# A change to a kernel

A Trainium2 kernel in raw Bass. Each change is traced through the code before it is run; then its result is given, and at the end why.

## The inputs

From the reference program:

~~~python
kernel_name = 'mk_gnn_resnorm_d4_gnn_r8_9f2984'
~~~

The reference program's inputs, by name, type and shape:

~~~text
x: float32 [6250, 64]
src: int32 [200000]
dst: int32 [200000]
edge_attr_16: float32 [200000, 16]
edge_attr_64: float32 [200000, 64]
edge_weight1: float32 [200000, 1]
L0_gnn_u: float32 [1, 64]
L0_gnn_W1: float32 [64, 256]
L0_gnn_b1: float32 [256]
L0_gnn_W2: float32 [256, 64]
L0_gnn_b2: float32 [64]
L1_gnn_u: float32 [16, 1]
L1_gnn_W1: float32 [257, 128]
L1_gnn_b1: float32 [128]
L1_gnn_W2: float32 [128, 64]
L1_gnn_b2: float32 [64]
L1_gnn_gamma: float32 [64]
L1_gnn_beta: float32 [64]
L2_gnn_W1: float32 [128, 64]
L2_gnn_b1: float32 [64]
L2_gnn_W2: float32 [64, 64]
L2_gnn_b2: float32 [64]
L2_gnn_Wg: float32 [64, 64]
L2_gnn_bg: float32 [64]
L3_gnn_W_l: float32 [64, 64]
L3_gnn_b_l: float32 [64]
L3_gnn_W_r: float32 [64, 64]
L3_gnn_b_r: float32 [64]
L3_gnn_W_e: float32 [16, 64]
L3_gnn_att: float32 [4, 16]
L3_gnn_bias: float32 [64]
L3_gnn_gamma: float32 [64]
L3_gnn_beta: float32 [64]
~~~

## The kernel

This version passes the check below. Parts that the changes do not touch are left out, as marked.

~~~python
import itertools
import numpy as np
import concourse.bass as bass
from concourse import mybir
from contextlib import ExitStack
F32 = mybir.dt.float32
I32 = mybir.dt.int32
BF16 = mybir.dt.bfloat16
ALU = mybir.AluOpType
ACT = mybir.ActivationFunctionType
AX = mybir.AxisListType
ds = bass.ds
P = 128
N = 6250
E = 200000
D = 64
H = E // 2
# ... lines 18 to 20 left out
W = 512
C = 4
NG = H // W
TAIL = H - NG * W
AHEAD = 4
LAG = 3
UNROLL = 4
SEARCH_ROWS, SEARCH_KEYS = 35, 65
SR, SC = 64, E // 64
# ... lines 30 to 34 left out
HEADS, HC, ED = 4, 16, 16
LOGN = 18
SF = (1 << LOGN) // P
# ... lines 38 to 40 left out
class Stage(ExitStack):
# ... lines 42 to 44 left out
    def __exit__(self, *what):
        if self.sems and what[0] is None:
# ... lines 47 to 49 left out
class Group:
    def __init__(self, it, base, unroll=UNROLL):
        self.it, self.base, self.unroll = it, base, unroll
        self.n = base if it is None else it * unroll + base
        self.row = self.n * W
        self.w = TAIL if it is None and base == NG else W
        self.p = self.w // C
        self.zero = it is None and base == 0
        self.last = it is None and base == NG
        self.late = it is None and base + LAG > NG
    def slot(self, slots):
        return self.base % slots
    def turn(self, slots):
        return self.base // slots if self.it is None else self.it * (self.unroll // slots) + self.base // slots
def run_ticks(eng, a, b, steps, settled=LAG + AHEAD, unroll=UNROLL):
    def tick(t):
        for lag, step in steps:
            if 0 <= t - lag <= NG:
                step(Group(None, t - lag))
    end = min(b, NG)
    count = max(end - max(a, settled), 0) // unroll
    if count < 2:
        count, end = 0, b
    for t in range(a, end - count * unroll):
        tick(t)
    if count:
        with eng.Fori(0, count) as i:
            it = eng.snap(i)
            for t in range(end - count * unroll, end - (count - 1) * unroll):
                for lag, step in steps:
                    step(Group(it, t - lag, unroll))
        for t in range(end, b):
            tick(t)
def each_group(eng, *steps):
    run_ticks(eng, 0, NG + 1 + max(lag for lag, _ in steps), steps)
def wait_from(eng, sem, value):
    if not isinstance(value, int) or value > 0:
        eng.wait_ge(sem, value)
def snapped(eng, value):
    return value if isinstance(value, int) else eng.snap(value)
def by_edge(table, h, row, width):
    half = table[h * H:(h + 1) * H, :][ds(row, width), :]
    return half.rearrange("(p c) f -> p c f", c=C)
def interleaved(table, row, width):
    return table[ds(row, width), :].rearrange("(p k) f -> p (k f)", k=2 * C)
def both_halves(table, row, width):
    rows = table.rearrange("(h r) f -> r h f", h=2)[ds(row, width), :, :]
    return rows.rearrange("(p c) h f -> p h c f", c=C)
def index_loads(table, ix):
    for h in range(2):
# ... lines 100 to 105 stand in the diff
    return bank[0:q, :].rearrange("q (c p) -> q p c", c=C)[:, 0:g.p, :]
def turn_to_features(nc, bank, by_edges, g, ident, q=P):
    for cc in range(C):
        mm = nc.tensor.transpose(bank[0:q, cc * P:cc * P + g.p], by_edges[0:g.p, cc, :, :].rearrange("p h f -> p (h f)"), ident[0:g.p, 0:g.p])
    return mm
def turn_in_order(nc, bank, by_edges, g, ident):
    for cc in range(C):
        mm = nc.tensor.transpose(by_place(bank, g)[:, :, cc], by_edges[0:g.p, cc, :, :].rearrange("p h f -> p (h f)"), ident[0:g.p, 0:g.p])
    return mm
def turn_to_edges(nc, bank, t, g, ident):
    for cc in range(C):
        mm = nc.tensor.transpose(bank[0:g.p, cc, :], by_place(t, g)[:, :, cc], ident[:, :])
    return mm
def build(nc, x, src, dst, ea16, ea64, ew, w0a, b0a, w0b, b0b, u1, w1a, b1a, w1b, b1b, g1, be1,
          w2a, b2a, w2b, b2b, w2g, b2g, wl, bl, wr, br, we, att, bias3, g3, be3, out):
    ctx = ExitStack()
    with ctx:
        def dram(name, shape, dt):
            return nc.dram_tensor(name, shape, dt, kind="Internal").ap()
        t1 = dram("t1", [E, 2 * D], F32)
        t2 = dram("t2", [E, D], F32)
        t3 = dram("t3", [E, T3], F32)
        tops = dram("tops", [2 * HEADS, H], F32)
        start2 = dram("start2", [E, D], F32)
        start3 = dram("start3", [E, D], F32)
        wsum = dram("wsum", [E, 1], F32)
        srcs_all, dsts_all = (dram(n, [P * SF, 1], I32) for n in ("srcs_all", "dsts_all"))
        srcs, dsts = srcs_all[0:E, :], dsts_all[0:E, :]
# ... lines 134 to 136 left out
        marks = dram("marks", [2, 2, 2, H], BF16)
# ... lines 138 to 140 left out
        def sb(c, name, shape, dt=F32):
            return c.enter_context(nc.sbuf_tensor(f"{name}_{next(serial)}", shape, dt))
        def ps(c, name, shape, dt=F32):
            return c.enter_context(nc.psum_tensor(f"{name}_{next(serial)}", shape, dt))
        def sem(c, name):
            c.sems.append(nc.alloc_semaphore(f"{name}_{next(serial)}"))
            return c.sems[-1]
        X = sb(ctx, "X", [P, NJ, D])
        ident = sb(ctx, "ident", [P, P])
# ... lines 150 to 154 left out
        ix3, ix4 = (sb(ctx, n, [P, NG + 1, 2, C], I32) for n in ("ix3", "ix4"))
        order = [{k: sb(ctx, f"{k}{o}", [P, NJ], dt) for k, dt in
                  (("first", I32), ("last", I32), ("span", F32), ("cnt", F32))} for o in range(2)]
        with Stage(nc) as c:
# ... lines 159 to 163 left out
            with Stage(nc) as cc:
                setup(nc, sb, ps, sem, x, src, dst, X, ident, nid, valid, sel2, si, di, flip,
                      Marks(nc, sb, ps, sem, cc, 0, dst, marks, ident, ew, wsum), ends)
            marks_1 = Marks(nc, sb, ps, sem, c, 1, srcs, marks, ident)
            sort_and_edge_sums(nc, sb, ps, sem, si, di, flip, srcs_all, dsts_all, ends, ends_1, marks_1, blank, src, ix4,
                               ea64, marks, t1, wsum, wn, ident, sel2)
        node_chain(nc, sb, ps, sem, X, order[0], order[1], srcs, nid, ident, prime, t1, (w2a[D:2 * D, :], w2a[0:D, :]), None, tabg[0], tabo[0], start2, tuple(index_loads(dsts, ix3)),
                   (wn, w0a, b0a, w0b, b0b, u1, w1a, b1a, w1b, b1b, g1, be1))
        edges_3(nc, sb, ps, sem, ix3, marks, tabg[0], start2, prime, start3, t2, ident, b2a, w2b, b2b, w2g, b2g)
        node_chain(nc, sb, ps, sem, X, order[1], order[0], dst, nid, ident, prime, t2, (wl, wr), (bl, br), tabg[1], tabo[1], start3)
        lasts = sb(ctx, "lasts", [P, NJ, T3])
        edges_4(nc, sb, ps, sem, ix4, ea16, marks, tabg[1], start3, prime, t3, tops, lasts, ident, sel2, we, att)
        finish_4(nc, sb, ps, sem, X, order[0], t3, tops, lasts, ident, valid, bias3, g3, be3, out)
def node_rows(flat):
    cut = FULLP // 16 * 16
    for a, b in ((0, cut), (cut, FULLP)):
        yield slice(a, b), NJ, flat[a * NJ:b * NJ, :].rearrange("(p j) f -> p j f", j=NJ)
    yield slice(FULLP, FULLP + 1), LASTJ, flat[FULLP * NJ:N, :].rearrange("(p j) f -> p j f", j=LASTJ)
ROW = LOGN - 7
def network():
    for k in range(1, LOGN + 1):
        if k >= ROW:
            yield "sign", k
        if k > ROW:
            yield "turn", k
            for j in range(k - 1, ROW - 1, -1):
                yield "step", k, j - ROW
# ... lines 191 to 201 left out
def setup(nc, sb, ps, sem, x, src, dst, X, ident, nid, valid, sel2, si, di, flip, marks, ends):
    with Stage(nc) as c:
# ... lines 204 to 210 left out
        with nc.Block() as block:
            @block.sync
            def _(sp):
# ... lines 214 to 217 left out
                for t, k in ((si, src), (di, dst)):
                    for part, rows in sort_rows(k):
                        sp.dma_start(t[part, 0:rows.shape[1]], rows).then_inc(pairs_in, 16)
# ... lines 221 to 227 left out
            def _(pool):
                nc.gpsimd.memset(zerop[:, :], 0.0).then_inc(made, 1)
                nc.gpsimd.memset(ones2[:, :], 1.0).then_inc(made, 1)
                nc.gpsimd.iota(nodei[:, :], pattern=[[1, NJ]], base=0, channel_multiplier=NJ).then_inc(made, 1)
                nc.gpsimd.iota(parti[:, :], pattern=[[0, 1]], base=0, channel_multiplier=1).then_inc(made, 1)
# ... lines 233 to 241 left out
            def _(dve):
# ... lines 243 to 251 left out
                for k in range(ROW, LOGN):
                    at = k - ROW + 1
# ... lines 254 to 263 left out
            def _(pe):
                pe.wait_ge(made, 5)
                marks.turn(pe)
def sort_rows(flat):
    full, rest = E // SF, E % SF
# ... lines 269 to 282 left out
def sort_and_edge_sums(nc, sb, ps, sem, si, di, flip, srcs, dsts, ends, ends_1, marks_1, blank, src, ix4, ea64, marks, t1, wsum, wn, ident, sel2):
    steps = list(network())
# ... lines 285 to 290 left out
    with Stage(nc) as c:
# ... lines 292 to 294 left out
        mk = [sb(c, f"mk{i}", [2, 2, W], BF16) for i in range(AHEAD)]
        feat = [sb(c, f"feat{i}", [P, W]) for i in range(2)]
        run = [[sb(c, f"run{k}{i}", [P, W]) for i in range(2)] for k in range(2)]
# ... lines 298 to 303 left out
        ea_in = [sem(c, f"ea_in{i}") for i in range(AHEAD)]
        stored = [sem(c, f"stored{i}") for i in range(2)]
        turned, spread, feats, summed, maxed, rowed, drained = (
            sem(c, n) for n in ("turned", "spread", "feats", "summed", "maxed", "rowed", "drained"))
# ... lines 308 to 320 left out
        with nc.Block() as block:
            @block.sync
            def _(sp):
                def load(g):
                    s, row = g.slot(AHEAD), snapped(sp, g.row)
                    wait_from(sp, spread, g.n - AHEAD + 1)
                    for h in range(2):
                        sp.dma_start(ea[s][0:g.p, :, h, :], by_edge(ea64, h, row, g.w)).then_inc(ea_in[s], 16)
                    sp.dma_start(mk[s][:, :, 0:g.w], marks[0][:, :, ds(row, g.w)]).then_inc(ea_in[s], 16)
                index_rows = list(index_loads(src, ix4))
                sp.wait_ge(blank.cleared, 1)
                for n in range(NG + 1):
                    if n % 16 == 8 and index_rows:
                        to, rows_in = index_rows.pop(0)
                        sp.dma_start(to, rows_in).then_inc(indexed, 16)
# ... lines 336 to 343 left out
            def _(pool):
# ... lines 345 to 363 left out
            def _(dve):
# ... lines 365 to 383 left out
                for i, what in enumerate(steps):
# ... lines 385 to 388 left out
                    else:
                        dve.wait_ge(step, done)
                        if what[0] == "sign":
                            at = what[1] - ROW
                            nc.vector.tensor_scalar(then[:, :], now[:, :], flip[:, at:at + 1], None, ALU.mult).then_inc(step, 1)
# ... lines 394 to 433 left out
            def _(pe):
# ... lines 435 to 456 left out
                def turn_keys(t):
                    pe.wait_ge(step, TURNS[t])
                    now, _ = keys_at(t)
# ... lines 460 to 468 left out
            def _(act):
# ... lines 470 to 482 left out
                def keys_back(t):
                    _, then = keys_at(t)
# ... lines 485 to 491 left out
class Marks:
    def __init__(self, nc, sb, ps, sem, c, o, key, marks, ident, ew=None, wsum=None):
        self.nc, self.o, self.flat, self.marks, self.ident, self.ew, self.wsum = nc, o, key.rearrange("e o -> (e o)"), marks, ident, ew, wsum
# ... lines 495 to 507 left out
    def load(self, sp):
        rows = self.flat.rearrange("(p f) -> p f", f=SC)
        sp.dma_start(self.edge[:, 1:SC + 1], rows).then_inc(self.edges_in, 16)
        with self.nc.allow_non_contiguous_dma(reason="one key of each row"):
            sp.dma_start(self.edge[1:SR, 0:1], rows[0:SR - 1, SC - 1:SC]).then_inc(self.edges_in, 16)
        if self.ew is not None:
            sp.dma_start(self.wt[:, :], self.ew.rearrange("(p f) o -> p (f o)", f=SC)).then_inc(self.w_in, 16)
# ... lines 515 to 549 left out
    def turn(self, pe):
        nc = self.nc
        pe.wait_ge(self.carries, 2)
        nc.tensor.matmul(self.pe1[:, 0:SR], self.wrun[:, SC - 1:SC], self.ident[0:SR, 0:SR], start=True, stop=True)
        nc.tensor.matmul(self.pe1[:, SR:2 * SR], self.wprod[:, SC - 1:SC], self.ident[0:SR, 0:SR], start=True, stop=True).then_inc(self.cturn, 1)
        pe.wait_ge(self.cback, 2)
        nc.tensor.matmul(self.pe2[:, :], self.cscan[:, 0:SR], self.ident[0:1, 0:1], start=True, stop=True).then_inc(self.cturn, 1)
class Ends:
    def __init__(self, nc, sb, ps, sem, c, key, info, nid, rowlast, lent=None):
# ... lines 559 to 567 left out
        self.below1, self.below2, self.below3, self.row, self.upto, self.before = (
            sb(c, n, [P, NJ]) for n in ("below1", "below2", "below3", "row", "upto", "before"))
# ... lines 570 to 572 left out
        self.tops_in, self.lows, self.prefill, self.rows_in, self.keys_in, self.v, self.shifted = (
            sem(c, n) for n in ("tops_in", "lows", "prefill", "rows_in", "keys_in", "v", "shifted"))
    def load(self, sp):
        flat = self.key.rearrange("e o -> (e o)")
        block_last = flat.rearrange("(q s) -> q s", s=KT * KC)[:, KT * KC - 1:KT * KC].rearrange("q o -> o q")
        with self.nc.allow_non_contiguous_dma(reason="the last key of each block"):
            sp.dma_start(self.top[:, 0:KT], block_last.to_broadcast((P, KT))).then_inc(self.tops_in, 16)
            sp.dma_start(self.low[:, :], flat.rearrange("(q r s) -> q r s", r=KT, s=KC)[:, :, KC - 1]).then_inc(self.lows, 16)
# ... lines 581 to 655 left out
        nc.vector.tensor_scalar(info["first"][:, :], self.f1[:, :], float(NONE), None, ALU.add).then_inc(self.v, 1)
        nc.vector.tensor_scalar(info["last"][:, :], self.l2[:, :], float(NONE), None, ALU.add).then_inc(self.v, 1)
class SortedEnds(Ends):
# ... lines 659 to 661 left out
        self.last = sb(c, "last", [P, SF // SORTED_KEYS], I32)
# ... lines 663 to 670 left out
    def load(self, pool):
        pool.wait_ge(self.lows, 32)
        pool.dma_start(self.top[:, 0:SORTED_BLOCKS], self.blocklast[0:SORTED_BLOCKS, :].rearrange("b o -> o b").to_broadcast((P, SORTED_BLOCKS))).then_inc(self.tops_in, 16)
# ... lines 674 to 722 left out
        self.nc, self.zeros = nc, sb(c, "zeros", [P, self.width])
        self.flat = table.rearrange("r f -> (r f)").rearrange("(p n) -> p n", p=P)
# ... lines 725 to 739 left out
def node_chain(nc, sb, ps, sem, X, info, info_next, key, nid, ident, prime, source, weights, biases, tabg, tabo, start, indices=(), mlp=None):
    width = 2 * D if mlp else D
    FEW = 13 if mlp else 0
    NU = len(UNITS)
    with Stage(nc) as c:
# ... lines 745 to 747 left out
        keyi, feature, at, place = (sb(c, n, [P, 1], I32) for n in ("keyi", "feature", "at", "place"))
# ... lines 749 to 754 left out
        cleared, small_in, weights_in, chain, ready, indexed = (sem(c, n) for n in ("cleared", "small_in", "weights_in", "chain", "ready", "indexed"))
        rows_in = [sem(c, f"rows_in{u}") for u in range(NU)]
# ... lines 757 to 786 left out
        with nc.Block() as block:
            @block.sync
            def _(sp):
                sp.dma_start(carry[:, :], source[H - 1:H, :].to_broadcast((P, width))).then_inc(small_in, 16)
                sp.dma_start(keyi[:, :], key[H:H + 1, :].to_broadcast((P, 1))).then_inc(small_in, 16)
                if mlp:
                    sp.dma_start(W1[:, :], w0a).then_inc(weights_in, 16)
                    sp.dma_start(W2[:, :, :], w0b.rearrange("(q p) f -> p q f", q=2)).then_inc(weights_in, 16)
                    with nc.allow_non_contiguous_dma(reason="biases by partition"):
                        sp.dma_start(B1[:, :], b0a.rearrange("(q p) -> p q", q=2)).then_inc(weights_in, 16)
                        sp.dma_start(C1[:, :], column_of(b1a)).then_inc(weights_in, 16)
                        sp.dma_start(VU[:, :], w1a[4 * D:4 * D + 1, :].rearrange("o f -> f o")).then_inc(weights_in, 16)
                    sp.dma_start(UB[:, :], u1[0:1, 0:1].to_broadcast((P, 1))).then_inc(weights_in, 16)
                    with nc.allow_non_contiguous_dma(reason="biases by partition"):
                        sp.dma_start(B2[:, :], column_of(b0b)).then_inc(weights_in, 16)
                        sp.dma_start(C2[:, :], column_of(b1b)).then_inc(weights_in, 16)
                    sp.dma_start(V1a[:, :], w1a[D:3 * D, :]).then_inc(weights_in, 16)
                    sp.dma_start(V1b[0:D, :], w1a[0:D, :]).then_inc(weights_in, 16)
                    sp.dma_start(V1b[D:P, :], w1a[3 * D:4 * D, :]).then_inc(weights_in, 16)
                    sp.dma_start(V2[:, :], w1b).then_inc(weights_in, 16)
                    sp.dma_start(GA[:, :], row_of(g1)).then_inc(weights_in, 16)
                    sp.dma_start(BE[:, :], row_of(be1)).then_inc(weights_in, 16)
# ... lines 809 to 812 left out
                for to, index_rows in indices:
                    sp.dma_start(to, index_rows).then_inc(indexed, 16)
# ... lines 815 to 822 left out
            def _(pool):
                nc.gpsimd.iota(feature[:, :], pattern=[[0, 1]], base=0, channel_multiplier=1).then_inc(placed, 1)
                pool.wait_ge(cleared, 1)
                for u, (a, k) in enumerate(UNITS):
                    for j in range(a, a + k):
                        nc.gpsimd.indirect_dma_start(G[:, j, :], None, source, bass.IndirectOffsetOnAxis(ap=info["last"][:, j:j + 1], axis=0),
                                                     bounds_check=E - 1, oob_is_err=False).then_inc(rows_in[u], 16)
                for u, (a, k) in enumerate(UNITS):
                    pool.wait_ge(rowed, u + 1)
                    for j in range(a, a + k):
                        nc.gpsimd.indirect_dma_start(start, bass.IndirectOffsetOnAxis(ap=info_next["first"][:, j:j + 1], axis=0), rows[:, j, D:2 * D], None,
                                                     bounds_check=E - 1, oob_is_err=False).then_inc(firsts, 16)
# ... lines 835 to 839 left out
            def _(pe):
                def turn(kind, u, columns, rows_of):
                    n, (a, k) = turn_no[kind, u], UNITS[u]
                    wait_from(pe, copies, n - 1)
                    for j in range(k):
                        mm = nc.tensor.transpose(p_turn[n % 2][0:rows_of, j * P:(j + 1) * P], columns(j), ident[:, :])
                    mm.then_inc(turns, 1)
# ... lines 847 to 905 left out
                if mlp:
                    pe.wait_ge(weights_in, 16 * 14)
# ... lines 908 to 917 left out
            def _(act):
                def copy(kind, u, to, rows_of):
                    n, (a, k) = turn_no[kind, u], UNITS[u]
                    act.wait_ge(turns, n + 1)
                    nc.scalar.activation(to[0:rows_of, 0:k * P], p_turn[n % 2][0:rows_of, 0:k * P], ACT.Copy).then_inc(copies, 1)
# ... lines 923 to 985 left out
                if mlp:
                    act.wait_ge(weights_in, 16 * 14)
# ... lines 988 to 995 left out
            def _(dve):
# ... lines 997 to 1043 left out
                def combine(u):
                    a, k = UNITS[u]
                    dve.wait_ge(rows_in[u], 16 * k)
# ... lines 1047 to 1049 left out
                def centre_1(u):
# ... lines 1051 to 1058 left out
                    link(nc.vector.tensor_tensor(v[1][:, 0:k, :], v[0][:, 0:k, :], GA[:, :].unsqueeze(1).to_broadcast((P, k, D)), ALU.mult))
                    link(nc.vector.tensor_tensor(v[0][:, 0:k, :], v[1][:, 0:k, :], BE[:, :].unsqueeze(1).to_broadcast((P, k, D)), ALU.add))
# ... lines 1061 to 1064 left out
                def pooled(u):
                    a, k = UNITS[u]
                    dve.wait_ge(rows_in[u], 16 * k)
# ... lines 1068 to 1080 left out
                def biased_rows(u):
                    a, k = UNITS[u]
                    dve.wait_ge(tabbed, u + 1)
                    nc.vector.tensor_tensor(rows[:, a:a + k, :], p_tab[:, 0:k, :], BIAS[:, :].unsqueeze(1).to_broadcast((P, k, 2 * D)), ALU.add).then_inc(rowed, 1)
                nc.vector.memset(G[:, :, :], 0.0).then_inc(cleared, 1)
                link(nc.vector.memset(eps[:, :], EPS))
                if mlp:
# ... lines 1088 to 1097 left out
                    dve.wait_ge(weights_in, 16 * 14)
# ... lines 1099 to 1105 left out
                    nc.vector.tensor_copy(s_sum[:, 0:1], reset[:, 0:1]).then_inc(ready, 1)
                link(nc.vector.tensor_scalar(atleast[:, :], info["cnt"][:, :], 1.0, None, ALU.max))
                link(nc.vector.reciprocal(per[:, :], atleast[:, :]))
                dve.wait_ge(small_in, 64 + 32 * bool(biases))
                dve.wait_ge(placed, 1)
                nc.vector.tensor_scalar(at[:, :], keyi[:, :], 6, None, ALU.logical_shift_left).then_inc(placed, 1)
                nc.vector.tensor_scalar(feature[:, :], feature[:, :], D - 1, None, ALU.bitwise_and).then_inc(placed, 1)
                dve.wait_ge(placed, 3)
                nc.vector.tensor_tensor(place[:, :], at[:, :], feature[:, :], ALU.bitwise_or).then_inc(placed, 1)
                link(nc.vector.tensor_tensor(SC[:, :, :], per_node(info["span"]), per_feature(carry[:, 0:D]), ALU.mult))
                if mlp:
                    link(nc.vector.tensor_tensor(MC[:, :, :], per_node(reset), per_feature(carry[:, D:2 * D]), ALU.add))
                for t in TICKS:
                    if mlp:
                        due(t, (5, open_0), (6, spread_0), (12, spread_1), (FEW + 1, spread_2), (7, scale_0), (5, centre_0), (FEW + 2, scale_2), (13, centre_1), (7, combine))
                        if t > 1:
                            due(t, (0, z_0))
# ... lines 1123 to 1151 stand in the diff
                sp.wait_ge(zeroed, 2)
                for h in range(2):
                    at = slice(h * D, (h + 1) * D)
                    for t, w in ((W2, w2b), (WG, w2g)):
                        sp.dma_start(t[at, at], w).then_inc(weights_in, 16)
# ... lines 1157 to 1174 stand in the diff
                    s = g.slot(AHEAD)
                    wait_from(pool, turned_got, g.n - AHEAD + 1)
                    for cc in range(C):
                        for h in range(2):
                            nc.gpsimd.indirect_dma_start(got[s][0:g.p, cc, h, :], None, tabg,
                                                         bass.IndirectOffsetOnAxis(ap=ix[0:g.p, g.n, h, cc:cc + 1], axis=0)).then_inc(got_in[s], 16)
                for n in range(NG + 1):
                    gather(Group(None, n))
            @block.tensor
            def _(pe):
                pe.wait_ge(weights_in, 160)
                nc.tensor.transpose(p_gate[:, 0:P], W2[:, :], ident[:, :]).then_inc(folds, 1)
                pe.wait_ge(folded, 1)
                nc.tensor.matmul(p_inter[0][:, 0:P], W2T[:, :], WG[:, :], start=True, stop=True)
                nc.tensor.matmul(p_inter[1][:, 0:1], WG[:, :], B2[:, :], start=True, stop=True).then_inc(folds, 1)
                pe.wait_ge(folded, 3)
                def interact(g):
                    s = g.slot(2)
                    pe.wait_ge(relued, g.n + 1)
                    wait_from(pe, summed, g.n - 1)
                    nc.tensor.matmul(p_inter[s][:, 0:g.w], W2[:, :], hid[s][:, 0:g.w], start=True, stop=True).then_inc(mixed, 1)
                    wait_from(pe, gates, g.n)
                    nc.tensor.matmul(p_gate[:, 0:g.w], WF[:, :], hid[s][:, 0:g.w], start=True, stop=True).then_inc(scored, 1)
                def turn_back(g):
                    s = g.slot(2)
                    pe.wait_ge(summed, g.n + 1)
# ... lines 1201 to 1210 stand in the diff
                    wait_from(pe, added, g.n - 1)
                    turn_in_order(nc, p_got[g.slot(2)], got[s], g, ident).then_inc(turned_got, 1)
                each(pe, (3, interact), (5, turn_back), (0, first_rows), (1, gathered_rows))
            @block.scalar
            def _(act):
                act.wait_ge(weights_in, 160)
                def gates_of(g):
                    s = g.slot(2)
                    act.wait_ge(scored, g.n + 1)
                    wait_from(act, products, g.n - 1)
                    nc.scalar.activation(gate[s][:, 0:g.w], p_gate[:, 0:g.w], ACT.Sigmoid, bias=BF[:, 0:1]).then_inc(gates, 1)
                def to_rows(g):
                    s = g.slot(2)
                    act.wait_ge(rowed, g.n + 1)
                    wait_from(act, stored[s], 16 * g.turn(2))
                    nc.scalar.activation(rows[s][0:g.p, :, :, :].rearrange("p h c f -> p c h f"),
                                         p_out[0:g.p, :, :].rearrange("p c (h f) -> p c h f", h=2), ACT.Copy).then_inc(drained, 1)
                    act.wait_ge(drained, g.n + 1)
                    act.dma_start(both_halves(t2, g.row, g.w), rows[s][0:g.p, :, :, :].rearrange("p h c f -> p h (c f)")).then_inc(stored[s], 16)
# ... lines 1230 to 1234 left out
                act.wait_ge(folded, 3)
                each(act, (3, gates_of), (5, to_rows), (1, relu))
                for s in range(2):
                    act.wait_ge(stored[s], 16 * ((NG + 2 - s) // 2))
            @block.vector
            def _(dve):
                nc.vector.memset(W2[:, :], 0.0).then_inc(zeroed, 1)
                nc.vector.memset(WG[:, :], 0.0).then_inc(zeroed, 1)
                nc.vector.memset(zeros[:, :], 0.0).then_inc(blank, 1)
                dve.wait_ge(folds, 1)
                nc.vector.tensor_copy(W2T[:, :], p_gate[:, 0:P]).then_inc(folded, 1)
                dve.wait_ge(folds, 2)
                nc.vector.tensor_copy(WF[:, :], p_inter[0][:, 0:P]).then_inc(folded, 1)
                nc.vector.tensor_tensor(BF[:, :], p_inter[1][:, 0:1], BG[:, :], ALU.add).then_inc(folded, 1)
                def multiply(g):
                    s = g.slot(2)
                    dve.wait_ge(gates, g.n + 1)
                    dve.wait_ge(mixed, g.n + 1)
# ... lines 1253 to 1271 stand in the diff
                    dve.wait_ge(owned, g.n + 1)
                    dve.wait_ge(turned_got, g.n + 1)
                    wait_from(dve, relued, g.n - 1)
                    nc.vector.tensor_tensor(pre[s][:, 0:g.w], own[s][:, 0:g.w], p_got[s][:, 0:g.w], ALU.add).then_inc(added, 1)
                each(dve, (4, multiply), (4, accumulate), (0, spread), (1, add))
def edges_4(nc, sb, ps, sem, ix, ea16, marks, tabg, start, prime, t3, tops, lasts, ident, sel2, we, att):
    R = 2 * HEADS
    with Stage(nc) as c:
        WE, AT = sb(c, "WE", [2 * ED, P]), sb(c, "AT", [P, P])
        AV = sb(c, "AV", [P, 1])
        blocks = [sb(c, f"blocks{i}", [P, P]) for i in range(3)]
        first, got = ([sb(c, f"{n}{i}", [P, C, 2, D]) for i in range(AHEAD)] for n in ("first", "got"))
        ea = [sb(c, f"ea{i}", [P, C, 2, ED]) for i in range(AHEAD)]
        mk = [sb(c, f"mk{i}", [P, W], BF16) for i in range(AHEAD)]
        rs = [sb(c, f"rs{i}", [2, W], BF16) for i in range(AHEAD)]
        own, fifth, act_in, logit, expo, decay, run, den = (
            [sb(c, f"{n}{i}", [P, W]) for i in range(2)] for n in ("own", "fifth", "act_in", "logit", "expo", "decay", "run", "den"))
        theirs = [sb(c, f"theirs{i}", [P, W]) for i in range(4)]
        eat = [sb(c, f"eat{i}", [2 * ED, W]) for i in range(2)]
        top = [sb(c, f"top{i}", [P, 1 + W]) for i in range(2)]
        rows = [sb(c, f"rows{i}", [P, 2, C, T3]) for i in range(2)]
        p_first, p_got, p_reset, p_small, p_pre, p_out = (
            ps(c, n, [P, C * P]) for n in ("p_first", "p_got", "p_reset", "p_small", "p_pre", "p_out"))
        p_logit = [ps(c, f"p_logit{i}", [P, C * P]) for i in range(2)]
        zeroed, made, weights_in = (sem(c, n) for n in ("zeroed", "made", "weights_in"))
        first_in, got_in, mk_in = ([sem(c, f"{n}{i}") for i in range(AHEAD)] for n in ("first_in", "got_in", "mk_in"))
        stored, tops_out = ([sem(c, f"{n}{i}") for i in range(2)] for n in ("stored", "tops_out"))
        (resets, turned_first, turned_ea, turned_got, featured, gotten, summed_ea, owned, added, leaked, scored,
         logits, fifthed, carried, maxed, lefts, shifted, falls, grown, decayed, weighted, summed, dens, rowed, smalls, drained, drained_small) = (
            sem(c, n) for n in ("resets", "turned_first", "turned_ea", "turned_got", "featured", "gotten", "summed_ea",
                                "owned", "added", "leaked", "scored", "logits", "fifthed", "carried", "maxed", "lefts", "shifted", "falls", "grown",
                                "decayed", "weighted", "summed", "dens", "rowed", "smalls", "drained", "drained_small"))
        with nc.Block() as block:
            @block.sync
            def _(sp):
                sp.wait_ge(zeroed, 1)
                for h in range(2):
                    sp.dma_start(WE[h * ED:(h + 1) * ED, h * D:(h + 1) * D], we).then_inc(weights_in, 16)
                    with nc.allow_non_contiguous_dma(reason="the heads' vectors by partition"):
                        sp.dma_start(AV[h * D:(h + 1) * D, :], column_of(att.rearrange("a f -> (a f)"))).then_inc(weights_in, 16)
                def load(g):
                    s, row, pairs = g.slot(AHEAD), snapped(sp, g.row), snapped(sp, g.row * 2)
                    wait_from(sp, resets, g.n - AHEAD + 1)
                    wait_from(sp, owned, g.n - AHEAD + 1)
                    sp.dma_start(first[s][0:g.p, :, :, :].rearrange("p c h f -> p (c h f)"), interleaved(start, pairs, 2 * g.w)).then_inc(first_in[s], 16)
                    for h in range(2):
                        sp.dma_start(ea[s][0:g.p, :, h, :], by_edge(ea16, h, row, g.w)).then_inc(first_in[s], 16)
                        sp.dma_start(mk[s][h * D:(h + 1) * D, 0:g.w], marks[0][h, 0:1, ds(row, g.w)].to_broadcast((D, g.w))).then_inc(mk_in[s], 16)
                    sp.dma_start(rs[s][:, 0:g.w], marks[0][:, 1, ds(row, g.w)]).then_inc(first_in[s], 16)
                def store_top(g):
                    s = g.slot(2)
                    sp.wait_ge(maxed, g.n + 1)
                    sp.dma_start(tops[:, ds(snapped(sp, g.row), g.w)], top[s][0:P:HC, 1:1 + g.w]).then_inc(tops_out[s], 16)
                each_group(sp, (0, load), (5, store_top))
                for s in range(2):
                    sp.wait_ge(tops_out[s], 16 * ((NG + 2 - s) // 2))
            @block.gpsimd
            def _(pool):
                nc.gpsimd.memset(blocks[0][:, :], 1.0).then_inc(made, 1)
                pool.wait_ge(made, 1)
                nc.gpsimd.affine_select(out=blocks[1][:, :].rearrange("p (r f) -> p r f", r=R), in_=blocks[0][:, :].rearrange("p (r f) -> p r f", r=R),
                                        compare_op=ALU.is_ge, fill=0.0, base=0, pattern=[[-HC, R], [0, HC]], channel_multiplier=1).then_inc(made, 1)
                pool.wait_ge(made, 2)
                nc.gpsimd.affine_select(out=blocks[2][:, :].rearrange("p (r f) -> p r f", r=R), in_=blocks[1][:, :].rearrange("p (r f) -> p r f", r=R),
                                        compare_op=ALU.is_ge, fill=0.0, base=HC - 1, pattern=[[HC, R], [0, HC]], channel_multiplier=-1).then_inc(made, 1)
                def gather(g):
                    s = g.slot(AHEAD)
                    wait_from(pool, turned_got, g.n - AHEAD + 1)
                    for cc in range(C):
# ... lines 1341 to 1343 left out
                for n in range(NG + 1):
                    gather(Group(None, n))
            @block.tensor
            def _(pe):
                pe.wait_ge(weights_in, 64)
                pe.wait_ge(zeroed, 2)
                def turn_back(g):
                    pe.wait_ge(summed, g.n + 1)
                    wait_from(pe, drained, g.n)
                    turn_to_edges(nc, p_out[:, :].rearrange("p (c q) -> p c q", c=C), run[g.slot(2)], g, ident).then_inc(rowed, 1)
                def first_rows(g):
                    s = g.slot(AHEAD)
                    pe.wait_ge(first_in[s], 64 * g.turn(AHEAD) + 64)
                    wait_from(pe, owned, g.n)
                    turn_in_order(nc, p_first, first[s], g, ident).then_inc(turned_first, 1)
# ... lines 1359 to 1363 left out
                def gathered_rows(g):
                    s = g.slot(AHEAD)
                    pe.wait_ge(got_in[s], 128 * g.turn(AHEAD) + 128)
# ... lines 1367 to 1375 left out
                def small_back(g):
# ... lines 1377 to 1381 left out
                    turn_to_edges(nc, p_small[:, :].rearrange("p (c q) -> p c q", c=C), den[g.slot(2)], g, ident).then_inc(smalls, 1)
                def score(g):
                    pe.wait_ge(leaked, g.n + 1)
                    wait_from(pe, summed, g.n - 1)
                    nc.tensor.matmul(p_logit[g.slot(2)][:, 0:g.w], AT[:, :], act_in[g.slot(2)][:, 0:g.w], start=True, stop=True).then_inc(scored, 1)
                    wait_from(pe, falls, g.n)
                    nc.tensor.matmul(p_reset[:, 0:g.w], sel2[:, :], rs[g.slot(AHEAD)][:, 0:g.w], start=True, stop=True).then_inc(resets, 1)
                each_group(pe, (2, score), (1, add_edge_terms), (0, first_rows), (3, turn_back), (3, small_back), (0, gathered_rows), (0, edge_rows))
            @block.scalar
            def _(act):
# ... lines 1392 to 1404 left out
                def exps(g):
# ... lines 1406 to 1408 left out
                    if not g.last:
                        wait_from(act, lefts, g.n)
                        nc.scalar.activation(top[1 - s][:, 0:1], top[s][:, W:W + 1], ACT.Copy).then_inc(carried, 1)
                    act.wait_ge(falls, g.n + 1)
                    wait_from(act, summed, g.n - 1)
                    nc.scalar.activation(decay[s][:, 0:g.w], expo[s][:, 0:g.w], ACT.Exp).then_inc(decayed, 1)
                def to_rows(g):
                    s = g.slot(2)
                    wait_from(act, stored[s], 16 * g.turn(2))
# ... lines 1418 to 1424 left out
                def store(g):
                    s = g.slot(2)
                    act.wait_ge(drained_small, g.n + 1)
                    act.dma_start(both_halves(t3, g.row, g.w), rows[s][0:g.p, :, :, :].rearrange("p h c f -> p h (c f)")).then_inc(stored[s], 16)
# ... lines 1429 to 1432 left out
                act.wait_ge(zeroed, 4)
                each_group(act, (2, exps), (1, fifths), (3, to_rows), (3, store), (0, their_rows), (0, edge_rows), (1, keep_logits))
                for s in range(2):
                    act.wait_ge(stored[s], 16 * ((NG + 2 - s) // 2))
            @block.vector
            def _(dve):
                nc.vector.memset(WE[:, :], 0.0).then_inc(zeroed, 1)
                dve.wait_ge(weights_in, 64)
                dve.wait_ge(made, 3)
                nc.vector.tensor_scalar(AT[:, :], blocks[2][:, :], AV[:, 0:1], None, ALU.mult).then_inc(zeroed, 1)
                for t in rows:
                    nc.vector.memset(t[:, :, :, D + HEADS:T3], 0.0).then_inc(zeroed, 1)
                nc.vector.memset(top[0][:, 0:1], NEG).then_inc(zeroed, 1)
                nc.vector.memset(lasts[:, :, :], 0.0).then_inc(zeroed, 1)
                dve.wait_ge(zeroed, 6)
                def maximum(g):
                    s = g.slot(2)
                    wait_from(dve, tops_out[s], 16 * g.turn(2))
# ... lines 1451 to 1454 left out
                    nc.vector.tensor_tensor_scan(top[s][:, 1:1 + g.w], p_reset[:, 0:g.w], logit[s][:, 0:g.w],
                                                 NEG if g.zero else top[1 - s][:, W:W + 1], ALU.add, ALU.max).then_inc(maxed, 1)
# ... lines 1457 to 1465 left out
                def spread(g):
                    s = g.slot(2)
                    dve.wait_ge(mk_in[g.slot(AHEAD)], 32 * g.turn(AHEAD) + 32)
                    dve.wait_ge(turned_first, g.n + 1)
                    wait_from(dve, owned, g.n)
                    wait_from(dve, added, g.n - 1)
                    nc.vector.tensor_tensor_scan(own[s][:, 0:g.w], mk[g.slot(AHEAD)][:, 0:g.w], p_first[:, 0:g.w],
                                                 prime[:, 0:1] if g.zero else own[1 - s][:, W - 1:W], ALU.mult, ALU.add).then_inc(owned, 1)
                def attend(g):
# ... lines 1475 to 1477 left out
                    nc.vector.tensor_tensor(p_pre[:, 0:g.w], own[s][:, 0:g.w], p_pre[:, 0:g.w], ALU.add).then_inc(added, 1)
# ... lines 1479 to 1483 left out
                def accumulate(g):
# ... lines 1485 to 1489 left out
                    nc.vector.tensor_tensor_scan(den[s][:, 0:g.w], decay[s][:, 0:g.w], p_logit[s][:, 0:g.w],
                                                 0.0 if g.zero else den[1 - s][:, W - 1:W], ALU.mult, ALU.add).then_inc(dens, 1)
# ... lines 1492 to 1495 left out
                    wait_from(dve, summed, g.n)
                    nc.vector.tensor_tensor_scan(run[s][:, 0:g.w], decay[s][:, 0:g.w], p_logit[s][:, 0:g.w],
                                                 0.0 if g.zero else run[1 - s][:, W - 1:W], ALU.mult, ALU.add).then_inc(summed, 1)
# ... lines 1499 to 1501 left out
def finish_4(nc, sb, ps, sem, X, info, t3, tops, rows, ident, valid, bias3, g3, be3, out):
    NU = len(PARTS)
    cut = PARTS[SPLIT][0]
    with Stage(nc) as c:
# ... lines 1506 to 1510 left out
        part, mean, square_mean, inner, var, sd, rs = (sb(c, n, [P, D]) for n in ("part", "mean", "square_mean", "inner", "var", "sd", "rs"))
        ones, fmax, spanned = sb(c, "ones", [P, P]), sb(c, "fmax", [P, HEADS]), sb(c, "spanned", [P, 1])
        base, where = sb(c, "base", [HEADS, 1], I32), sb(c, "where", [HEADS, 1], I32)
# ... lines 1514 to 1522 left out
        rows_in = [sem(c, f"rows_in{u}") for u in range(NU)]
        ys, total, centred, squared, added, spread, rooted, scaled_up, gelus, zs, q2s, spreads, roots, done = (
            sem(c, n) for n in ("ys", "total", "centred", "squared", "added", "spread", "rooted", "scaled_up", "gelus", "zs", "q2s", "spreads", "roots", "done"))
        with nc.Block() as block:
            @block.sync
            def _(sp):
                sp.dma_start(carry[:, 0:D + HEADS], t3[H - 1:H, 0:D + HEADS].to_broadcast((P, D + HEADS))).then_inc(small_in, 16)
                with nc.allow_non_contiguous_dma(reason="the heads' maxima where the first half ends"):
                    sp.dma_start(carry[:, D + HEADS:T3], tops[0:HEADS, H - 1:H].rearrange("a o -> o a").to_broadcast((P, HEADS))).then_inc(small_in, 16)
# ... lines 1532 to 1540 left out
            def _(pool):
                nc.gpsimd.iota(base[:, :], pattern=[[0, 1]], base=(HEADS - 1) * H, channel_multiplier=H).then_inc(based, 1)
                for u, (a, k) in enumerate(PARTS):
                    for j in range(a, a + k):
                        nc.gpsimd.indirect_dma_start(rows[:, j, :], None, t3, bass.IndirectOffsetOnAxis(ap=info["last"][:, j:j + 1], axis=0),
                                                     bounds_check=E - 1, oob_is_err=False).then_inc(rows_in[u], 16)
                    if u == 0:
                        pool.wait_ge(placed, 2)
                        nc.gpsimd.indirect_dma_start(final[:, :], None, tops.rearrange("a r -> (a r)").rearrange("(n o) -> n o", o=1),
                                                     bass.IndirectOffsetOnAxis(ap=where[:, :], axis=0),
                                                     bounds_check=2 * HEADS * H - 1, oob_is_err=False).then_inc(final_in, 16)
            @block.tensor
            def _(pe):
# ... lines 1554 to 1556 left out
                nc.tensor.matmul(p_final[:, :], final[:, 0:1].to_broadcast((HEADS, P)), ident[0:HEADS, 0:HEADS], start=True, stop=True).then_inc(turned, 1)
# ... lines 1558 to 1565 left out
            def _(act):
# ... lines 1567 to 1595 left out
            def _(dve):
# ... lines 1597 to 1658 left out
                link(nc.vector.tensor_copy(ends[:, :], info["last"][:, :]))
# ... lines 1660 to 1738 left out
~~~

## The check

Each version is built for the chip and then run in the instruction-level simulator with its race detector on. The run must end, and the outputs must be finite and agree with the reference within bounds. A version can fail by a data race, a semaphore race, a deadlock, NaN or inf, wrong values, a read of memory that it has not written, or a refusal by the build. The simulator fills memory that was never written with NaN and refuses most reads of bytes that still belong to an earlier tile. The race detector takes semaphore waits and drains, with what follows from them, as order. Queue order serves between TensorE's matmuls and transposes, except in the row-tile case below; on another engine it does not order a compute instruction's write after an earlier compute instruction's read, whatever the distance. It also counts as data races, when nothing orders them, two engines on one PSUM bank and 32-partition quadrant, reads included; two matmuls from different row tiles of one tiling mode into one bank and quadrant; and two Pool instructions in which different Q7 cores both read or both write the same 16 partitions, the cores being counted from each operand's start partition. A wait on an engine's compute instruction covers its earlier compute instructions. Most reads of SBUF or PSUM bytes last written under another tensor's name are refused, padding included.

## Change 1, to the kernel above

~~~diff
--- before.py
+++ after.py
@@ -100,6 +100,17 @@
         half = table[h * H:(h + 1) * H, :]
         yield ix[:, 0:NG, h, :], half[0:NG * W, :].rearrange("(g p c) o -> p g (c o)", p=P, c=C)
         yield ix[0:TAIL // C, NG, h, :], half[NG * W:H, :].rearrange("(p c) o -> p (c o)", c=C)
+def batches(size):
+    for b in range(-(-(NG + 1) // size)):
+        yield b, range(size * b, min(size * (b + 1), NG + 1))
+def rows_of(table, groups):
+    a, full = groups[0] * W, sum(1 for n in groups if n < NG)
+    if full:
+        yield slice(0, P), slice(0, full), table[2 * a:2 * (a + full * W), :].rearrange("(g p k) f -> p g (k f)", p=P, k=2 * C)
+    if groups[-1] == NG:
+        yield slice(0, TAIL // C), full, table[2 * NG * W:2 * H, :].rearrange("(p k) f -> p (k f)", k=2 * C)
+def width_of(groups):
+    return sum(TAIL if n == NG else W for n in groups)
 def by_place(t, g):
     return t[:, 0:g.w].rearrange("q (p c) -> q p c", c=C)
 def by_block(bank, g, q=P):
@@ -1123,29 +1134,30 @@
                     else:
                         due(t, (FEW + 1, spread_2), (FEW + 5, biased_rows), (FEW + 2, scale_2), (FEW, pooled))
 def edges_3(nc, sb, ps, sem, ix, marks, tabg, start, prime, next_start, t2, ident, b2a, w2b, b2b, w2g, b2g):
-    MARKS, LAGS, ROUND = 8, 5, 8
+    PAIR, MARKS, LAGS, ROUND = 2, 8, 5, 8
+    BLANK = E * D // P // 50
     with Stage(nc) as c:
-        zeros = sb(c, "zeros", [P, 2 * C * D])
+        zeros = sb(c, "zeros", [P, BLANK])
         blank, blanked = sem(c, "blank"), sem(c, "blanked")
         W2, WG, W2T, WF = (sb(c, n, [P, P]) for n in ("W2", "WG", "W2T", "WF"))
         B1, B2, BG, BF = (sb(c, n, [P, 1]) for n in ("B1", "B2", "BG", "BF"))
-        first = [sb(c, f"first{i}", [P, C, 2, D]) for i in range(AHEAD)]
-        mk = [sb(c, f"mk{i}", [P, W], BF16) for i in range(MARKS)]
+        first = [sb(c, f"first{i}", [P, PAIR, C, 2, D]) for i in range(AHEAD)]
+        mk = [sb(c, f"mk{i}", [P, MARKS * W], BF16) for i in range(2)]
         got = [sb(c, f"got{i}", [P, C, 2, D]) for i in range(AHEAD)]
         own, pre, hid, gate, run = ([sb(c, f"{n}{i}", [P, W]) for i in range(2)] for n in ("own", "pre", "hid", "gate", "run"))
         rows = [sb(c, f"rows{i}", [P, 2, C, D]) for i in range(2)]
         p_gate = ps(c, "p_gate", [P, C * P])
         p_first, p_got, p_inter = ([ps(c, f"{n}{i}", [P, C * P]) for i in range(2)] for n in ("p_first", "p_got", "p_inter"))
         p_out = ps(c, "p_out", [P, C, P])
-        zeroed, weights_in, folds, folded = (sem(c, n) for n in ("zeroed", "weights_in", "folds", "folded"))
+        zeroed, weights_in, folds, folded, tail_in = (sem(c, n) for n in ("zeroed", "weights_in", "folds", "folded", "tail_in"))
         first_in, got_in = ([sem(c, f"{n}{i}") for i in range(AHEAD)] for n in ("first_in", "got_in"))
-        mk_in = [sem(c, f"mk_in{i}") for i in range(MARKS)]
+        mk_in = [sem(c, f"mk_in{i}") for i in range(2)]
         stored = [sem(c, f"stored{i}") for i in range(2)]
         (turned_first, turned_got, owned, added, relued, mixed, scored, gates, products, summed, rowed, drained) = (
             sem(c, n) for n in ("turned_first", "turned_got", "owned", "added", "relued", "mixed",
                                 "scored", "gates", "products", "summed", "rowed", "drained"))
         def each(eng, *steps):
-            run_ticks(eng, 0, NG + 1 + max(lag for lag, _ in steps), steps, MARKS + LAGS, ROUND)
+            run_ticks(eng, 0, NG + 1 + max(lag for lag, _ in steps), steps, 2 * MARKS + LAGS, 2 * ROUND)
         with nc.Block() as block:
             @block.sync
             def _(sp):
@@ -1157,18 +1169,28 @@
                     with nc.allow_non_contiguous_dma(reason="biases by partition"):
                         for t, b in ((B1, b2a), (B2, b2b), (BG, b2g)):
                             sp.dma_start(t[at, :], column_of(b)).then_inc(weights_in, 16)
-                def load(g):
-                    s, m, row, pairs = g.slot(AHEAD), g.slot(MARKS), snapped(sp, g.row), snapped(sp, g.row * 2)
-                    wait_from(sp, summed, g.n - MARKS + 1)
+                def load_marks(b, groups):
+                    a, w = groups[0] * W, width_of(groups)
+                    wait_from(sp, summed, groups[0] - MARKS)
                     for h in range(2):
-                        at = slice(h * D, (h + 1) * D)
-                        sp.dma_start(mk[m][at, 0:g.w], marks[1][h, 0:1, ds(row, g.w)].to_broadcast((D, g.w))).then_inc(mk_in[m], 16)
-                    wait_from(sp, turned_first, g.n - AHEAD + 1)
-                    sp.dma_start(first[s][0:g.p, :, :, :].rearrange("p c h f -> p (c h f)"), interleaved(start, pairs, 2 * g.w)).then_inc(first_in[s], 16)
-                    sp.dma_start(interleaved(next_start, pairs, 2 * g.w), zeros[0:g.p, :]).then_inc(blanked, 16)
+                        sp.dma_start(mk[b % 2][h * D:(h + 1) * D, 0:w], marks[1][h, 0:1, a:a + w].to_broadcast((D, w))).then_inc(mk_in[b % 2], 16)
+                def load_first(b, groups):
+                    s, pieces = b % AHEAD, list(rows_of(start, groups))
+                    wait_from(sp, turned_first, groups[0] - PAIR * (AHEAD - 1))
+                    for part, at, rows_in in pieces:
+                        to = first[s][part, at, :, :, :]
+                        to = to.rearrange("p g c h f -> p g (c h f)") if isinstance(at, slice) else to.rearrange("p c h f -> p (c h f)")
+                        sp.dma_start(to, rows_in).then_inc(first_in[s] if isinstance(at, slice) else tail_in, 16)
+                flat = next_start.rearrange("r f -> (r f)").rearrange("(p n) -> p n", p=P)
                 sp.wait_ge(blank, 1)
-                each(sp, (0, load))
-                sp.wait_ge(blanked, 16 * (NG + 1))
+                for b, groups in batches(PAIR):
+                    if groups[0] % MARKS == 0:
+                        load_marks(groups[0] // MARKS, range(groups[0], min(groups[0] + MARKS, NG + 1)))
+                    load_first(b, groups)
+                    if b % 2 == 0 or b == 97:
+                        k = b // 2 + b % 2
+                        sp.dma_start(flat[:, k * BLANK:(k + 1) * BLANK], zeros[:, :]).then_inc(blanked, 16)
+                sp.wait_ge(blanked, 16 * 50)
             @block.gpsimd
             def _(pool):
                 def gather(g):
@@ -1201,10 +1223,13 @@
                     wait_from(pe, drained, g.n)
                     turn_to_edges(nc, p_out, run[s], g, ident).then_inc(rowed, 1)
                 def first_rows(g):
-                    s = g.slot(AHEAD)
-                    pe.wait_ge(first_in[s], 16 * g.turn(AHEAD) + 16)
+                    s = g.slot(PAIR * AHEAD) // PAIR
+                    if g.last:
+                        pe.wait_ge(tail_in, 16)
+                    else:
+                        pe.wait_ge(first_in[s], 16 * g.turn(PAIR * AHEAD) + 16)
                     wait_from(pe, owned, g.n - 1)
-                    turn_in_order(nc, p_first[g.slot(2)], first[s], g, ident).then_inc(turned_first, 1)
+                    turn_in_order(nc, p_first[g.slot(2)], first[s][:, g.slot(PAIR), :, :, :], g, ident).then_inc(turned_first, 1)
                 def gathered_rows(g):
                     s = g.slot(AHEAD)
                     pe.wait_ge(got_in[s], 128 * g.turn(AHEAD) + 128)
@@ -1253,19 +1278,21 @@
                     nc.vector.scalar_tensor_tensor(out=p_inter[s][:, 0:g.w], in0=p_inter[s][:, 0:g.w], scalar=B2[:, 0:1], in1=gate[s][:, 0:g.w],
                                                    op0=ALU.add, op1=ALU.mult).then_inc(products, 1)
                 def spread(g):
-                    s, m = g.slot(2), g.slot(MARKS)
-                    dve.wait_ge(mk_in[m], 32 * g.turn(MARKS) + 32)
+                    s, m = g.slot(2), g.slot(2 * MARKS) // MARKS
+                    at = g.slot(MARKS) * W
+                    dve.wait_ge(mk_in[m], 32 * g.turn(2 * MARKS) + 32)
                     dve.wait_ge(turned_first, g.n + 1)
                     wait_from(dve, owned, g.n)
                     wait_from(dve, added, g.n - 1)
-                    nc.vector.tensor_tensor_scan(own[s][:, 0:g.w], mk[m][:, 0:g.w], p_first[s][:, 0:g.w],
+                    nc.vector.tensor_tensor_scan(own[s][:, 0:g.w], mk[m][:, at:at + g.w], p_first[s][:, 0:g.w],
                                                  prime[:, 0:1] if g.zero else own[1 - s][:, W - 1:W], ALU.mult, ALU.add).then_inc(owned, 1)
                 def accumulate(g):
                     s = g.slot(2)
                     dve.wait_ge(products, g.n + 1)
                     wait_from(dve, summed, g.n)
                     wait_from(dve, rowed, g.n - 1)
-                    nc.vector.tensor_tensor_scan(run[s][:, 0:g.w], mk[g.slot(MARKS)][:, 0:g.w], p_inter[s][:, 0:g.w],
+                    at = g.slot(MARKS) * W
+                    nc.vector.tensor_tensor_scan(run[s][:, 0:g.w], mk[g.slot(2 * MARKS) // MARKS][:, at:at + g.w], p_inter[s][:, 0:g.w],
                                                  0.0 if g.zero else run[1 - s][:, W - 1:W], ALU.mult, ALU.add).then_inc(summed, 1)
                 def add(g):
                     s = g.slot(2)
~~~

### Trace

1. The diff, hunk by hunk.
 - Helpers: `batches`, `rows_of` and `width_of` are new.
 - Buffers of `edges_3`: `zeros` becomes [P, BLANK], `first` holds two groups in each of four slots, and `mk` is two tiles of 8*W bf16.
 - Semaphores: `mk_in` shrinks from eight to two, and `tail_in` is added.
 - `each`: settled 2*8+5 = 21, unroll 16.
 - SP: `load` inside `each` gives way to a static loop with `load_marks`, `load_first` and 50 blanking DMAs.
 - PE `first_rows`: new slot, wait and pair index.
 - DVE `spread` and `accumulate`: new `mk` tile, column offset and wait.

2. Constants. H = 100000, NG = 195, TAIL = 160 and TAIL // C = 40. `batches(2)` gives ceil(196/2) = 98 batches, b = 0..97, the last being groups 194 and 195. BLANK = 200000*64/128/50 = 2000.

3. Space. `first` grows from 8192 to 16384 bytes per partition, `mk` from 8192 to 16384, and `zeros` from 2048 to 8000. The `edges_3` tiles come to 8000 + 2048 + 16 + 16384 + 16384 + 8192 + 20480 + 4096 = 75600 bytes. In `edges_4`, the sixteen `own`..`den` tiles (32768), `first` and `got` (16384), `theirs` (8192), `mk`, `rs`, `eat` and `top` (about 16.4 KB) and `lasts` already exceed that over the same persistent tiles. Space closes without the omitted lines. No PSUM tile changes.

4. Does the blanking cover `next_start` exactly? `flat` is [128, 100000]. `b % 2 == 0` gives b = 0, 2, ..., 96, so k = 0..48; b = 97 gives k = 48 + 1 = 49. That is 50 disjoint pieces of 2000 columns, the last ending at 100000. The final wait, `sp.wait_ge(blanked, 16 * 50)`, needs the full count of all of them. The source is filled by `nc.vector.memset(zeros[:, :], 0.0).then_inc(blank, 1)` over the whole wider tile, and SP waits for `blank` before the loop. Every byte is written before it is read.

5. Shapes in `load_first`. For b = 0, `table[0:2048, :]` viewed as `(g p k) f -> p g (k f)` is [128, 2, 512], and `first[0][0:128, 0:2]` becomes [128, 2, 512]. Each group takes 1024 rows with p outside k, the layout of the removed `interleaved`. For b = 97, `full` is 1. The first piece is rows 198656 to 199680 into pair index 0. The tail piece is rows 199680 to 200000, 320 rows as [40, 512], into `first[1][0:40, 1]`, where the index is an int and the second rearrange is the one used. It increments `tail_in`. Partitions come from dim 0 on the SBUF side, as the Trainium skill's SBUF page requires.

6. Is a `first` slot overwritten early? Batch b waits for `turned_first` at 2b - 6, and the previous user of slot b % 4 is batch b - 4, groups 2b-8 and 2b-7. Their completion makes the count 2b - 6. For b = 3 the value is 0 and the slot is fresh; b = 4 waits for 2 and b = 97 for 188, after group 187. This order holds.

7. Does PE read the right slot after the right count? `g.slot(PAIR * AHEAD) // PAIR` is (n % 8)//2, which equals b % 4. The wait is 16*(n//8) + 16.
 - n = 0: slot 0, value 16. n = 9: slot 0, pair 1, value 32; batch 4 supplies the second 16.
 - n = 194: slot 1, pair 0, value 400; batches 1, 5, ..., 97 are 25 and give 400.
 - n = 195: slot (195 % 8)//2 = 1, pair 1, `tail_in` 16, matching step 5.
 Can a later batch's increments meet an earlier wait? Batch b + 4 is issued only after `turned_first` reaches 2b + 2, past both waits of batch b. The Trainium skill's DMA page warns that intermediate counts say nothing about which bytes landed; only full counts of one transfer per slot are awaited here.

8. Loop form. For PE, b = 201, end = 195 and count = 174//16 = 10, so static ticks run 0..34, the loop covers bases from t = 35..50 and the remainder starts at 195. With unroll 16, `turn(8)` is it*2 + base//8 and `turn(16)` is it + base//16, both equal to the floor of n over the slots. 8, 16, 4 and 2 all divide 16, so the slots of `base` are those of n. The smallest n in the loop is 30, so no wait value is negative. At it = 9, t = 50, n is 194: the tail stays static, where `g.last` is set.

9. `mk` batches. `groups[0] % 8 == 0` holds for 0, 8, ..., 192, so m = 0..24. Each issues two DMAs, 32 counts, on `mk_in[m % 2]`. The last has width 3*512 + 160 = 1696, from column 98304 to 100000. `spread` at n = 195 uses tile (195 % 16)//8 = 0, offset 3*512 = 1536, ends at 1696 and waits for 32*12 + 32 = 416; the 13 even batches give 416. At n = 20, the tile is 0, the offset is 2048 and the wait is 64, met by m = 2.

10. Are marks overwritten while still needed? Batch m waits for `summed` at 8m - 8; the tile's previous groups end at 8m - 9. `accumulate` of 8m - 9 is the last reader, and the earlier `spread` reads on DVE are covered by a wait on a later DVE instruction. `accumulate` takes no `mk_in` wait, but its group's `spread` ran four ticks earlier on that engine after the wait and fed `owned`. A third batch's counts arrive only after those waits, so each wait has one set of increments.

11. Can SP stall for ever at `load_marks`? Take m = 2: SP waits for `summed` at 8 with groups 0..15 of `first` issued and both mark tiles loaded. `accumulate(7)` is in DVE tick 11, preceded by `spread(10)`; its marks and rows are there. `interact(7)` is in PE tick 10, preceded by `first_rows(9)`. `accumulate(7)` needs `rowed` at 6, from `turn_back(5)` in PE tick 10. ACT and Pool do not wait on SP for later groups. Generally tick 8m - 5 is needed and groups through 8m - 1 are loaded. At `load_first`, `turned_first` 2b - 6 needs only tick 2b - 7, whose rows and marks are already issued. No cycle forms.

12. Operand legality. `first[s][:, g.slot(PAIR), :, :, :]` is [P, C, 2, D], what `turn_in_order` indexes. `mk[m][:, at:at + g.w]` is bf16 at an element-aligned offset, with the same scan operands. The broadcast into 64 partitions keeps its form at larger width; descriptors stay far under 65,535.

13. Weighing. Counts, slots, tails, reuse orders and stalls all close. The riskiest new access is the `mk` tile refill, closed by `wait_from(sp, summed, groups[0] - MARKS)`; next is the tail read, closed by `pe.wait_ge(tail_in, 16)`. The omitted lines of `edges_3` are a small residual risk. The forecast is that the version should pass.

Verdict before the run: it passes the check (chance of passing: 90 in 100).

### Result

The version passed the check.

## Why change 1 passed

A near version failed with a semaphore race:

~~~text
SemaphoreRace: PE (I-16342) waits for semaphore $107 first_in1_350 >= 400, which can be met by SP (I-10231) (incremented it to 400) and also by SP (I-10232) (incremented it to 416): on hardware the wait may pass after either.
~~~

From that version to this one:

~~~diff
--- before.py
+++ after.py
@@ -1150,5 +1150,5 @@
         p_first, p_got, p_inter = ([ps(c, f"{n}{i}", [P, C * P]) for i in range(2)] for n in ("p_first", "p_got", "p_inter"))
         p_out = ps(c, "p_out", [P, C, P])
-        zeroed, weights_in, folds, folded = (sem(c, n) for n in ("zeroed", "weights_in", "folds", "folded"))
+        zeroed, weights_in, folds, folded, tail_in = (sem(c, n) for n in ("zeroed", "weights_in", "folds", "folded", "tail_in"))
         first_in, got_in = ([sem(c, f"{n}{i}") for i in range(AHEAD)] for n in ("first_in", "got_in"))
         mk_in = [sem(c, f"mk_in{i}") for i in range(2)]
@@ -1181,5 +1181,5 @@
                         to = first[s][part, at, :, :, :]
                         to = to.rearrange("p g c h f -> p g (c h f)") if isinstance(at, slice) else to.rearrange("p c h f -> p (c h f)")
-                        sp.dma_start(to, rows_in).then_inc(first_in[s], 16)
+                        sp.dma_start(to, rows_in).then_inc(first_in[s] if isinstance(at, slice) else tail_in, 16)
                 flat = next_start.rearrange("r f -> (r f)").rearrange("(p n) -> p n", p=P)
                 sp.wait_ge(blank, 1)
@@ -1225,5 +1225,8 @@
                 def first_rows(g):
                     s = g.slot(PAIR * AHEAD) // PAIR
-                    pe.wait_ge(first_in[s], 16 * g.turn(PAIR * AHEAD) + (32 if g.it is None and g.base // PAIR == NG // PAIR else 16))
+                    if g.last:
+                        pe.wait_ge(tail_in, 16)
+                    else:
+                        pe.wait_ge(first_in[s], 16 * g.turn(PAIR * AHEAD) + 16)
                     wait_from(pe, owned, g.n - 1)
                     turn_in_order(nc, p_first[g.slot(2)], first[s][:, g.slot(PAIR), :, :, :], g, ident).then_inc(turned_first, 1)
~~~

It could most easily have broken at the last pair. Batch 97 loads group 194 and the 40-partition tail of group 195 with two DMAs into `first[1]`. In the near version both incremented `first_in[1]`: batches 1, 5, ..., 97 bring it to 16 * 25 = 400, and the tail to 416, the two values in the message.

Its PE wait asked for 416 only under `g.it is None and g.base // PAIR == NG // PAIR`. Group 194 is inside the `Fori` (it = 9, base = 50), so `g.it` is not None and it waits for 16 * 24 + 16 = 400. The message prints no group, but only group 194's `first_rows` waits for 400 on `first_in[1]`, so PE (I-16342) is that wait, and SP (I-10231) and (I-10232), which bring it to 400 and 416, are the main and tail loads.

The passing version sends the tail to `tail_in`; only `g.last` waits for it. `first_in[1]` then ends at 400, and only batch 97's main load brings it there. The next increment of a slot is issued only after `wait_from(sp, turned_first, groups[0] - PAIR * (AHEAD - 1))`.

The deciding rule is behind the message: a wait for DMA increments races with an increment that it did not count when that increment is ordered neither after the wait nor after the increments that it counted, as with the tail load's here. The Trainium skill's DMA page gives the chip's reason: two DMAs in flight on one semaphore can fill the count before the earlier one lands. Not run on a chip.

The trace in hindsight. Steps 5, 7 and 8 decided it together: the tail increments `tail_in`, the 25 batches give 400, and n = 194 falls at it = 9, t = 50, while the tail stays static. The recount of slots, waits, the loop split, the mark offsets and the 75600 bytes agrees with the code.



Step 3's comparison needs `lasts`, whose NJ and T3 are set in left-out lines. Step 11's claim about ACT rests partly on the left-out lines around `relu`; Pool's lines are all printed. The pass settles both doubts for the build and the simulator. Step 13 ranked the `mk` refill above the tail read; the near version broke at the tail.

To carry over. When loads are batched and a batch may need two DMAs, check that every increment which a wait does not count is ordered after the wait or after the increments that it counts, including for the last full group that a rolled loop handles with the general wait.
